# A change to a kernel

A Trainium2 kernel in raw Bass. Each change is traced through the code before it is run; then its result is given, and at the end why.

## The inputs

From the reference program:

~~~python
kernel_name = 'mk_xattn_ffn_d2_seqx_r4_1ad2f1'
~~~

The reference program's inputs, by name, type and shape:

~~~text
x: float32 [32, 256, 256]
ctx_768: float32 [32, 77, 192]
L0_xattn_Wq: float32 [256, 1024]
L0_xattn_Wk: float32 [192, 1024]
L0_xattn_Wv: float32 [192, 1024]
L0_xattn_Wo: float32 [1024, 256]
L0_xattn_bo: float32 [256]
L0_ffn_w_gate: int32 [768, 256]
L0_ffn_w_up: int32 [768, 256]
L0_ffn_w_down: int32 [256, 768]
L1_xattn_Wq: float32 [256, 1024]
L1_xattn_Wk: float32 [192, 1024]
L1_xattn_Wv: float32 [192, 1024]
L1_xattn_Wo: float32 [1024, 256]
L1_xattn_bo: float32 [256]
L1_ffn_rhs: float32 [256, 256]
~~~

## The kernel

This version passes the check below. Parts that the changes do not touch are left out, as marked.

~~~python
from contextlib import ExitStack
import numpy as np
import concourse.bass as bass
from concourse import mybir
ALU = mybir.AluOpType
ACT = mybir.ActivationFunctionType
F32 = mybir.dt.float32
F32R = mybir.dt.float32r
F16 = mybir.dt.float16
I32 = mybir.dt.int32
AX_X = mybir.AxisListType.X
P = 128
HEADS, DH = 16, 64
UNITS = 4
HPU = HEADS // UNITS
PPU = HPU // 2
EPS = 1e-5
INT8_MAX = 127.0
MAGIC = 1.5 * 2.0 ** 23
def xattn_ffn_kernel(nc, x, ctx, wq0, wk0, wv0, wo0, bo0, w_gate, w_up, w_down,
                     wq1, wk1, wv1, wo1, bo1, rhs, out):
    B, NQ, D = x.shape
    NK, DC = ctx.shape[1], ctx.shape[2]
    INNER = HEADS * DH
    HID = w_gate.shape[0]
    QT = NQ // P
    KT = D // P
    MT = INNER // P
    HC = HID // P
# ... lines 30 to 35 left out
    NB = 2 * B
    G_SCALE = 0.5 / INT8_MAX
    FFN_SCALE = 0.5 / INT8_MAX ** 3
    stack = ExitStack()
    with stack:
        def sb(name, shape, dt, where=stack):
            return where.enter_context(nc.sbuf_tensor(name, shape, dt))
        def sem(name):
            return stack.enter_context(nc.semaphore(name))
        keys_d = [nc.dram_tensor(f"keys_{l}", (2, MT, P, TOK), F16).ap() for l in range(2)]
        vals_d = [nc.dram_tensor(f"vals_{l}", (2, TOK, INNER), F16).ap() for l in range(2)]
        mid_d = nc.dram_tensor("mid_x", (B, NQ, D), F32).ap()
# ... lines 48 to 55 left out
        bo_b = [sb(f"bo_b{l}", [P, D], F32) for l in range(2)]
# ... lines 57 to 61 left out
        psum = stack.enter_context(nc.psum_tensor("psum", [P, 8, 512], F32))
# ... lines 63 to 358 left out
        x_in = sb("x_in", [P, QT, D], F32)
        x_res = sb("x_res", [P, QT, D], F32)
        xn = sb("xn", [P, QT, D], F32)
        xT_h = sb("xT_h", [P, KT, NQ], F32R)
        xT_l = sb("xT_l", [P, KT, NQ], F32R)
# ... lines 364 to 369 left out
        qT_h = sb("qT_h", [P, PPU, NQ], F16)
        qT_l = sb("qT_l", [P, PPU, NQ], F16)
        nmax = sb("nmax", [P, QT, HPU], F32)
        ex = sb("ex", [P, QT, HPU, NK], F32)
        den = sb("den", [P, QT, HPU], F32)
        rden = sb("rden", [P, QT, HPU], F32)
        pr = sb("pr", [P, QT, HPU, NK], F32)
        pT_h = sb("pT_h", [NK, HPU, NQ], F16)
        pT_l = sb("pT_l", [NK, HPU, NQ], F16)
        oT_h = sb("oT_h", [P, PPU, NQ], F32R)
        oT_l = sb("oT_l", [P, PPU, NQ], F32R)
        x1 = sb("x1", [P, QT, D], F32)
        st2 = sb("st2", [P, QT, 6], F32)
        mv2 = sb("mv2", [P, QT, 2], F32)
        rs2 = sb("rs2", [P, QT], F32)
        ve2 = sb("ve2", [P, QT], F32)
        x2 = sb("x2", [P, QT, D], F32)
        x2T_h = sb("x2T_h", [P, KT, NQ], F32R)
        x2T_l = sb("x2T_l", [P, KT, NQ], F32R)
        th = sb("th", [P, 2, NQ], F32)
        sg = sb("sg", [P, 2, NQ], F32)
        hf = sb("hf", [P, 2, NQ], F32)
        hT_h = sb("hT_h", [P, HC, NQ], F32R)
        hT_l = sb("hT_l", [P, HC, NQ], F32R)
        am = sb("am", [P, QT], F32)
        lsc = sb("lsc", [P, QT], F32)
        linv = sb("linv", [P, QT], F32)
        q_a = sb("q_a", [P, QT, D], F32)
        q_b = sb("q_b", [P, QT, D], F32)
        q_i = sb("q_i", [P, QT, D], F16)
        qiT = sb("qiT", [P, KT, NQ], F16)
        ya = sb("ya", [P, QT, D], F32)
        y = sb("y", [P, QT, D], F32)
        SC = psum[:, 0:2, 0:HPU * NK]
        PT = psum[0:NK, 2:4, :].rearrange("p b (h q) -> p b h q", q=NQ)
        OV = psum[:, 4, :].rearrange("p (a q) -> p a q", q=NQ)
        OA = psum[:, 5, :].rearrange("p (t d) -> p t d", d=D)
        RG = [psum[:, 6 + i, :].rearrange("p (a q) -> p a q", q=NQ) for i in range(2)]
        s_kb = [sem(f"s_kb{u}") for u in range(UNITS)]
        s_vb = [sem(f"s_vb{u}") for u in range(UNITS)]
        s_x, s_xr = sem("s_x"), sem("s_xr")
        s_y = sem("s_y")
        s_st, s_mv, s_ve, s_rs, s_xn = (sem(f"s_{a}") for a in ("st", "mv", "ve", "rs", "xn"))
        s_xt, s_xh, s_xl = sem("s_xt"), sem("s_xh"), sem("s_xl")
        s_q, s_qh, s_ql = sem("s_q"), sem("s_qh"), sem("s_ql")
        s_s, s_m, s_e = sem("s_s"), sem("s_m"), sem("s_e")
        s_den, s_r, s_p = sem("s_den"), sem("s_r"), sem("s_p")
        s_t, s_ph, s_pl = sem("s_t"), sem("s_ph"), sem("s_pl")
        s_pv, s_oh, s_ol = sem("s_pv"), sem("s_oh"), sem("s_ol")
        s_oa = sem("s_oa")
        s_xb, s_x1 = sem("s_xb"), sem("s_x1")
        s_st2, s_mv2, s_ve2, s_rs2, s_x2 = (sem(f"s_{a}") for a in ("st2", "mv2", "ve2", "rs2", "x2"))
        s_xt2, s_x2h, s_x2l = sem("s_xt2"), sem("s_x2h"), sem("s_x2l")
# ... lines 423 to 428 stand in the diff
        x_src = [x.rearrange("b (t p) d -> b p t d", p=P), mid_d.rearrange("b (t p) d -> b p t d", p=P)]
        y_dst = [mid_d.rearrange("b (t p) d -> b p t d", p=P), out.rearrange("b (t p) d -> b p t d", p=P)]
        def as_f16(bank):
# ... lines 432 to 447 stand in the diff
                def load_keys(u, at, l):
                    cols = bass.ds(at, NK)
                    for part in range(2):
                        for a in range(2):
                            src = keys_d[l][part, u * PPU:(u + 1) * PPU, a * DH:(a + 1) * DH].rearrange(
                                "m p k -> p m k")[:, :, cols]
                            sp.dma_start(kb[u][a * DH:(a + 1) * DH, part, :, a * NK:(a + 1) * NK],
                                         src).then_inc(s_kb[u], 16)
                def load_values(u, at, l):
                    src = vals_d[l].rearrange("r k c -> k r c")[bass.ds(at, NK), :,
                                                               u * HPU * DH:(u + 1) * HPU * DH]
                    sp.dma_start(vb[u][:, :, :], src).then_inc(s_vb[u], 16)
                def load_x(dst, s, b, l):
                    sp.dma_start(dst, batch_of(x_src[l], b)).then_inc(s, 16)
# ... lines 462 to 508 stand in the diff
            def _(pe):
                def turn(dst, src):
                    for k in range(KT):
                        for t in range(QT):
# ... lines 513 to 527 stand in the diff
                    pe.wait_ge(s_p, n + 1)
                    pe.wait_ge(s_pl, 2 * n)
                    for a in range(PPU):
                        for b in range(2):
                            for t in range(QT):
# ... lines 533 to 539 stand in the diff
                                 ((wq_h[l], xT_h), (wq_h[l], xT_l), (wq_l[l], xT_h))]
                        for q, (ww, xx, k) in enumerate(terms):
                            last = pe.matmul(o[:, a, :], ww[:, k, w], xx[:, k, :], start=(q == 0),
                                             stop=(q == len(terms) - 1))
                    last.then_inc(s_q, 1)
                def project(n, u, l):
                    pe.wait_ge(s_ol, n + 1)
                    for t in range(QT):
                        for a in range(PPU):
                            ts, k = slice(t * P, (t + 1) * P), u * PPU + a
                            for q, (oo, ww) in enumerate(((oT_h, wo_h[l]), (oT_l, wo_h[l]), (oT_h, wo_l[l]))):
                                first = u == 0 and t == 0 and a == 0 and q == 0
                                last = pe.matmul(OA[:, t, :], oo[:, a, ts], ww[:, k, :], start=first,
                                                 stop=(u == UNITS - 1 and a == PPU - 1 and q == 2),
                                                 skip_group_check=True)
                    if u == UNITS - 1:
# ... lines 556 to 562 stand in the diff
                            for b in range(2):
                                hd = 2 * a + b
# ... lines 565 to 571 stand in the diff
                            last = pe.matmul(o[:, a, :], w[:, k, c * P:(c + 1) * P], xx[:, k, :], start=(q == 0),
                                             stop=(q == len(terms) - 1))
                    last.then_inc(s_g, 1)
                def down(t, o):
                    terms = [(c, hh) for c in range(HC) for hh in (hT_h, hT_l)]
                    for q, (c, hh) in enumerate(terms):
                        last = pe.matmul(o[:, 0, :], hh[:, c, t * P:(t + 1) * P], wdT[:, c, :], start=(q == 0),
                                         stop=(q == len(terms) - 1))
                    last.then_inc(s_d, 1)
                def quantised(t, o):
                    for k in range(KT):
# ... lines 583 to 648 stand in the diff
                def high(dst, src):
                    return act.activation(dst, src, ACT.Copy)
                act.wait_ge(s_xt, 1)
# ... lines 652 to 707 stand in the diff
                def low(dst, src, hi):
                    if hi.dtype == F32R:
                        hi = hi.bitcast(F32)
                    return dve.tensor_tensor(dst, src, hi, ALU.subtract)
                def stats(src, st, s_done):
                    for t in range(QT):
                        dve.bn_stats(st[:, t, :], src[:, t, :]).then_inc(s_done, 1)
                def aggregate(st, mv, s_done):
                    for t in range(QT):
                        dve.bn_aggr(mv[:, t, :], st[:, t, :]).then_inc(s_done, 1)
                def normalise(dst, src, mv, rs, s_rs_, s_done, g):
                    dve.wait_ge(s_rs_, g + 1)
                    for t in range(QT):
                        dve.tensor_scalar(dst[:, t, :], src[:, t, :], mv[:, t, 0:1], rs[:, t:t + 1],
                                          ALU.subtract, ALU.mult).then_inc(s_done, 1)
                dve.wait_ge(s_x, 16)
                stats(x_in, st1, s_st)
                dve.wait_ge(s_st, QT)
                aggregate(st1, mv1, s_mv)
                normalise(xn, x_in, mv1, rs1, s_rs, s_xn, 0)
                dve.wait_ge(s_xh, 1)
# ... lines 729 to 846 stand in the diff
                for u in range(UNITS):
                    pool.memset(kb[u][:, :, :, :], 0.0).then_inc(s_kz, 1)
                def inverse_deviation(mv, ve, rs, s_mv_, s_ve_, s_rs_, g):
                    pool.wait_ge(s_mv_, QT * (g + 1))
                    pool.tensor_tensor(ve[:, :], mv[:, :, 1], eps[:, :], ALU.add).then_inc(s_ve_, 1)
# ... lines 852 to 880 stand in the diff
        'L1_xattn_Wo', 'L1_xattn_bo', 'L1_ffn_rhs']
_OUTS = [((32, 256, 256), 'float32')]
def kernel(**inputs):
# ... lines 884 to 889 left out
    for name in _INS:
        a = _np.ascontiguousarray(inputs[name])
        arrays[f"in_{name}_dram"] = a
        args.append(nc.dram_tensor(f"in_{name}_dram", a.shape, _mybir.dt.from_np(a.dtype), kind="ExternalInput").ap())
    for i, (shape, dtype) in enumerate(_OUTS):
        dt = _mybir.dt.from_np(_np.dtype(dtype))
        args.append(nc.dram_tensor(f"out_{i}_dram", shape, dt, kind="ExternalOutput").ap())
# ... lines 897 to 899 left out
~~~

## The check

Each version is built for the chip and then run in the instruction-level simulator with its race detector on. The run must end, and the outputs must be finite and agree with the reference within bounds. A version can fail by a data race, a semaphore race, a deadlock, NaN or inf, wrong values, a read of memory that it has not written, or a refusal by the build. The simulator fills memory that was never written with NaN and refuses most reads of bytes that still belong to an earlier tile.

## Change 1, to the kernel above

~~~diff
--- before.py
+++ after.py
@@ -423,6 +423,7 @@
         s_g, s_th, s_sg, s_hf, s_hh, s_hl = (sem(f"s_{a}") for a in ("g", "th", "sg", "hf", "hh", "hl"))
         s_d, s_yd = sem("s_d"), sem("s_yd")
         s_am, s_ls, s_li, s_qa, s_qb, s_qi = (sem(f"s_{a}") for a in ("am", "ls", "li", "qa", "qb", "qi"))
+        s_yq = sem("s_yq")
         s_qt, s_qe = sem("s_qt"), sem("s_qe")
         s_a1, s_ya = sem("s_a1"), sem("s_ya")
         s_kz = sem("s_kz")
@@ -432,16 +433,71 @@
             return bank[:, 0, :].bitcast(F16).rearrange("p (k q) -> p k q", q=NQ)
         def batch_of(ap, b):
             return ap[bass.ds(b, 1)].rearrange("o p t d -> (o p) t d")
+        def layer_of(g):
+            return None if g < 0 or g >= NB else g // B
+        def uses(l2, l1, l0, ln):
+            out = []
+            for u in range(UNITS):
+                if u == 0 and l2 == 1:
+                    out.append(("turned_q", 0))
+                if u == 2 and l2 == 0:
+                    out.append(("down", 1))
+                if u == 3 and l0 is not None and ln is not None:
+                    out.append(("turned_x", 0))
+                if u == 3 and l1 == 0:
+                    out.append(("turned_x2", 0))
+                if l0 is not None and (u < UNITS - 1 or ln is not None):
+                    out.append(("q", u))
+                if l2 == 0:
+                    out += [[("gu", 2), ("gu", 3), ("gu", 4)], [("gu", 5), ("down", 0)], [], []][u]
+                if l1 == 0 and u == 3:
+                    out += [("gu", 0), ("gu", 1)]
+                if l2 == 1 and u == 1:
+                    out += [("down", 0), ("down", 1)]
+            return out
+        def released(use, h, l2, l1):
+            kind, k = use
+            if kind == "q":
+                return s_ql, UNITS * h + k + 2
+            if kind == "turned_x":
+                return s_xl, h + 2
+            if kind == "turned_x2":
+                return s_x2l, h
+            if kind == "turned_q":
+                return s_qe, h - 1 - B
+            if kind == "gu":
+                return s_hf, HC * (h - 1 if k < 2 else h - 2) + k + 1
+            if l2 == 0:
+                return s_yd, QT * (h - 2) + k + 1
+            return s_ya, QT * (h - 2 - B) + k + 1
+        kinds = {}
+        ring = [(("turned_x", 0), -1), (("q", UNITS - 1), -1)]
+        place = 0
+        peeled = [0, 1, B - 1, B, B + 1, NB - 1, NB, NB + 1]
+        for h in range(NB + 2):
+            ls = tuple(layer_of(h + d) for d in (-2, -1, 0, 1))
+            plan, here = {}, []
+            for q, use in enumerate(uses(*ls)):
+                before = (ring + here)[-2]
+                plan[use] = ((place + q) % 2, before)
+                here.append((use, 0))
+            place += len(here)
+            ring = [(use, d - 1) for use, d in (ring + here)[-2:]]
+            kinds[h] = (ls, plan)
+        for loop in (range(2, B - 1), range(B + 2, NB - 1)):
+            assert all(kinds[h] == kinds[loop[0]] for h in loop)
         def bodies(eng, body):
-            body(0, None, 0, 0)
-            with eng.Fori(1, B - 1) as h:
-                body(h, 0, 0, 0)
-            body(B - 1, 0, 0, 1)
-            body(B, 0, 1, 1)
-            with eng.Fori(B + 1, NB - 1) as h:
-                body(h, 1, 1, 1)
-            body(NB - 1, 1, 1, None)
-            body(NB, 1, None, None)
+            def one(h, like):
+                ls, plan = kinds[like]
+                body(h, plan, like, *ls)
+            for first, last in ((2, B - 1), (B + 2, NB - 1)):
+                for h in range(first - 2, first):
+                    one(h, h)
+                with eng.Fori(first, last) as h:
+                    one(h, first)
+                one(last, last)
+            one(NB, NB)
+            one(NB + 1, NB + 1)
         with nc.Block() as block:
             @block.sync
             def _(sp):
@@ -462,47 +518,51 @@
                 def ready(e):
                     return e if isinstance(e, int) else sp.snap(e)
                 sp.sem_inc(s_y, 16)
+                load_x(x_in[:, :, :], s_x, 0, 0)
                 sp.wait_ge(s_kz, UNITS)
-                load_x(x_in[:, :, :], s_x, 0, 0)
                 for u in range(UNITS):
                     load_keys(u, 0, 0)
-                for u in range(UNITS - 1):
+                for u in range(UNITS - 2):
                     load_values(u, 0, 0)
-                def body(h, lt, lh, ln):
+                def body(h, plan, like, l2, l1, l0, ln):
                     n = UNITS * h
-                    if lt is not None:
-                        b_tail = ready(h - 1 - lt * B)
-                    if lh is not None:
-                        b_own = ready(h - lh * B)
-                        at_own = ready((h - lh * B) * NK)
+                    if l2 is not None:
+                        b_out = ready(h - 2 - l2 * B)
+                    if l0 is not None:
+                        b_own = ready(h - l0 * B)
+                        at_own = ready((h - l0 * B) * NK)
                     if ln is not None:
                         b_next = ready(h + 1 - ln * B)
                         at_next = ready((h + 1 - ln * B) * NK)
-                    if lh is not None:
-                        if lt is not None:
-                            sp.wait_ge(s_pv, n)
-                        load_values(UNITS - 1, at_own, lh)
                     for u in range(UNITS):
-                        if ln is not None:
+                        if l0 is not None and ln is not None:
                             if u == 0:
                                 if ln == 1:
                                     sp.wait_ge(s_y, 16 * (h + 3 - B))
                                 sp.wait_ge(s_xn, QT * (h + 1))
                                 load_x(x_in[:, :, :], s_x, b_next, ln)
+                        if l0 is not None and u < 2:
+                            if l1 is not None:
+                                sp.wait_ge(s_pv, n + u - 1)
+                            load_values(u + 2, at_own, l0)
+                        if l0 is not None and ln is not None:
                             sp.wait_ge(s_s, n + u + 1)
                             load_keys(u, at_next, ln)
-                            if u > 0:
-                                sp.wait_ge(s_pv, n + u)
-                                load_values(u - 1, at_next, ln)
-                        if u == 1 and lh is not None:
-                            if lh == 1:
+                            if u >= 2:
+                                sp.wait_ge(s_pv, n + u - 1)
+                                load_values(u - 2, at_next, ln)
+                        if u == 2 and l0 is not None:
+                            if l0 == 1:
                                 sp.wait_ge(s_y, 16 * (h + 2 - B))
-                            if lt is not None:
+                            if l1 is not None:
                                 sp.wait_ge(s_x1, h)
-                            load_x(x_res[:, :, :], s_xr, b_own, lh)
-                    if lt is not None:
-                        sp.wait_ge(s_yd, QT * (h + 1))
-                        sp.dma_start(batch_of(y_dst[lt], b_tail), y[:, :, :]).then_inc(s_y, 16)
+                            load_x(x_res[:, :, :], s_xr, b_own, l0)
+                        if u == 2 and l2 is not None:
+                            if l2 == 0:
+                                sp.wait_ge(s_yd, QT * (h - 1))
+                            else:
+                                sp.wait_ge(s_yq, h - 1 - B)
+                            sp.dma_start(batch_of(y_dst[l2], b_out), y[:, :, :]).then_inc(s_y, 16)
                 bodies(sp, body)
                 sp.wait_ge(s_y, 16 * (NB + 1))
             @block.tensor
@@ -513,15 +573,16 @@
                             last = pe.transpose(dst[:, k, t * P:(t + 1) * P], src[:, t, k * P:(k + 1) * P],
                                                 (ident if src.dtype == F32 else ident16)[:, :])
                     return last
-                def scores(n, u):
+                def scores(n, u, k_need):
                     pe.wait_ge(s_ql, n + 1)
-                    pe.wait_ge(s_e, n)
+                    pe.wait_ge(s_kb[u], k_need)
+                    if not (isinstance(n, int) and n == 0):
+                        pe.wait_ge(s_e, n)
                     for t in range(QT):
                         for a in range(PPU):
                             o = SC[:, t, a * 2 * NK:(a + 1) * 2 * NK]
                             ts = slice(t * P, (t + 1) * P)
-                            terms = [(qT_h, 0), (qT_h, 1), (qT_l, 0)]
-                            for q, (w, part) in enumerate(terms):
+                            for q, (w, part) in enumerate(((qT_h, 0), (qT_h, 1), (qT_l, 0))):
                                 last = pe.matmul(o, w[:, a, ts], kb[u][:, part, a, :], start=(q == 0), stop=(q == 2))
                     last.then_inc(s_s, 1)
                 def turn_probabilities(n):
@@ -533,7 +594,7 @@
                                 last = pe.transpose(PT[:, a, b, t * P:(t + 1) * P], pr[:, t, 2 * a + b, :],
                                                     ident[:, :])
                         last.then_inc(s_t, 1)
-                def queries(n, u, l, o):
+                def queries(u, l, o):
                     for a in range(PPU):
                         w = slice((u * PPU + a) * P, (u * PPU + a + 1) * P)
                         terms = [(ww, xx, k) for k in range(KT) for ww, xx in
@@ -556,7 +617,8 @@
                         last.then_inc(s_oa, 1)
                 def weigh_values(n, u, v_need):
                     pe.wait_ge(s_vb[u], v_need)
-                    pe.wait_ge(s_ol, n)
+                    if not (isinstance(n, int) and n == 0):
+                        pe.wait_ge(s_ol, n)
                     for a in range(PPU):
                         pe.wait_ge(s_pl, 2 * n + a + 1)
                         for q, (part, pp) in enumerate(((0, pT_h), (0, pT_l), (1, pT_h))):
@@ -565,7 +627,7 @@
                                 last = pe.matmul(OV[b * DH:(b + 1) * DH, a, :], vb[u][:, part, hd * DH:(hd + 1) * DH],
                                                  pp[:, hd, :], start=(q == 0), stop=(q == 2))
                     last.then_inc(s_pv, 1)
-                def gate_up(p, c, o):
+                def gate_up(c, o):
                     for a, w in ((0, wgT), (1, wuT)):
                         terms = [(k, xx) for k in range(KT) for xx in (x2T_h, x2T_l)]
                         for q, (k, xx) in enumerate(terms):
@@ -583,66 +645,59 @@
                         last = pe.matmul(o[:, 0, :], qiT[:, k, t * P:(t + 1) * P], rhs_q[:, k, :], start=(k == 0),
                                          stop=(k == KT - 1))
                     last.then_inc(s_a1, 1)
-                pe.sem_inc(s_yd, QT)
                 pe.wait_ge(s_xn, QT)
                 turn(RG[0], xn).then_inc(s_xt, 1)
                 pe.wait_ge(s_xl, 1)
-                queries(0, 0, 0, RG[1])
-                def body(h, lt, lh, ln):
+                queries(0, 0, RG[1])
+                def body(h, plan, like, l2, l1, l0, ln):
                     n = UNITS * h
-                    held = []
-                    def bank(s, value):
-                        if len(held) >= 2:
-                            pe.wait_ge(*held[-2])
-                        elif lt is not None:
-                            pe.wait_ge(s_yd, QT * h)
-                        held.append((s, value))
-                        return RG[(len(held) - 1) % 2]
-                    def next_queries(u):
-                        if lh is not None and (u < UNITS - 1 or ln is not None):
+                    def bank(*use):
+                        where, (before, d) = plan[use]
+                        ls = kinds[like + d][0] if like + d >= 0 else (None, None, None, 0)
+                        pe.wait_ge(*released(before, h + d, ls[0], ls[1]))
+                        return RG[where]
+                    for u in range(UNITS):
+                        own = l0 if u > 0 else l1
+                        two = l0 if u > 1 else l1
+                        if two is not None:
+                            weigh_values(n + u - 2, (u - 2) % UNITS, 16 * (h if u < 2 else h + 1))
+                        if l2 == 0 and u == 2:
+                            down(1, bank("down", 1))
+                        if ("turned_q", 0) in plan and u == 0:
+                            pe.wait_ge(s_qi, h - 1 - B)
+                            turn(as_f16(bank("turned_q", 0)), q_i).then_inc(s_qt, 1)
+                        if ("turned_x", 0) in plan and u == 3:
+                            pe.wait_ge(s_xn, QT * (h + 2))
+                            turn(bank("turned_x", 0), xn).then_inc(s_xt, 1)
+                        if l0 is not None:
+                            scores(n + u, u, 64 * (h + 1))
+                        if own is not None:
+                            turn_probabilities(n + u - 1)
+                        if l1 == 0 and u == 3:
+                            pe.wait_ge(s_x2, QT * h)
+                            turn(bank("turned_x2", 0), x2).then_inc(s_xt2, 1)
+                        if ("q", u) in plan:
                             if u == UNITS - 1:
                                 pe.wait_ge(s_xl, h + 2)
-                            queries(n + u + 1, (u + 1) % UNITS, lh if u < UNITS - 1 else ln,
-                                    bank(s_ql, n + u + 2))
-                    p = h - 1
-                    pf = p
-                    if lt == 1:
-                        pf = p - B
-                    for u in range(UNITS):
-                        own = lh if u > 0 else lt
-                        if lh is not None:
-                            pe.wait_ge(s_kb[u], 64 * (h + 1))
-                            scores(n + u, u)
-                        if own is not None:
-                            turn_probabilities(n + u - 1)
-                        if u == 2 and lt == 0:
-                            pe.wait_ge(s_x2, QT * (p + 1))
-                            turn(bank(s_x2l, pf + 1), x2).then_inc(s_xt2, 1)
-                        if u == 2 and lt == 1:
-                            pe.wait_ge(s_qi, pf + 1)
-                            turn(as_f16(bank(s_qe, pf + 1)), q_i).then_inc(s_qt, 1)
-                        next_queries(u)
-                        two_back = lh if u > 1 else lt
-                        if two_back is not None and not (lt is None and u < 2):
-                            project(n + u - 2, (u - 2) % UNITS, two_back)
-                        if own is not None:
-                            weigh_values(n + u - 1, (u - 1) % UNITS, 16 * ((h if u == 0 else h + 1)))
-                        if u == 2 and ln is not None and lh is not None:
-                            pe.wait_ge(s_xn, QT * (h + 2))
-                            turn(bank(s_xl, h + 2), xn).then_inc(s_xt, 1)
-                        if lt == 0 and u >= 2:
-                            if u == 2:
-                                pe.wait_ge(s_x2l, pf + 1)
-                            for c in (range(0, 3) if u == 2 else range(3, HC)):
-                                gate_up(p, c, bank(s_hf, HC * pf + c + 1))
-                            if u == 3:
-                                pe.wait_ge(s_hl, HC * (pf + 1))
-                                for t in range(QT):
-                                    down(t, bank(s_yd, QT * (p + 1) + t + 1))
-                        if lt == 1 and u == 3:
-                            pe.wait_ge(s_qe, pf + 1)
+                            queries((u + 1) % UNITS, l0 if u < UNITS - 1 else ln, bank("q", u))
+                        if two is not None:
+                            if u == 2 and l1 is not None:
+                                pe.wait_ge(s_x1, h)
+                            project(n + u - 2, (u - 2) % UNITS, two)
+                        if l2 == 0 and u < 2:
+                            for c in ((2, 3, 4), (5,))[u]:
+                                gate_up(c, bank("gu", c))
+                            if u == 1:
+                                pe.wait_ge(s_hl, HC * (h - 1))
+                                down(0, bank("down", 0))
+                        if l1 == 0 and u == 3:
+                            pe.wait_ge(s_x2l, h)
+                            gate_up(0, bank("gu", 0))
+                            gate_up(1, bank("gu", 1))
+                        if l2 == 1 and u == 1:
+                            pe.wait_ge(s_qe, h - 1 - B)
                             for t in range(QT):
-                                quantised(t, bank(s_ya, QT * pf + t + 1))
+                                quantised(t, bank("down", t))
                 bodies(pe, body)
             @block.scalar
             def _(act):
@@ -652,56 +707,65 @@
                 high(xT_h[:, :, :], RG[0]).then_inc(s_xh, 1)
                 act.wait_ge(s_q, 1)
                 high(qT_h[:, :, :], RG[1]).then_inc(s_qh, 1)
-                def body(h, lt, lh, ln):
-                    n, p = UNITS * h, h - 1
-                    pf = p - B if lt == 1 else p
-                    place = -1
-                    def bank():
-                        nonlocal place
-                        place += 1
-                        return RG[place % 2]
+                def body(h, plan, like, l2, l1, l0, ln):
+                    n = UNITS * h
+                    def bank(*use):
+                        return RG[plan[use][0]]
+                    def tanh_gate(c, k):
+                        act.wait_ge(s_g, k + 1)
+                        act.activation(th[:, c % 2, :], bank("gu", c)[:, 0, :], ACT.Tanh,
+                                       scale=G_SCALE).then_inc(s_th, 1)
+                    def high_hidden(c, k):
+                        act.wait_ge(s_hf, k + 1)
+                        high(hT_h[:, c, :], hf[:, c % 2, :]).then_inc(s_hh, 1)
                     for u in range(UNITS):
-                        own = lh if u > 0 else lt
-                        m = n + u - 1
+                        own = l0 if u > 0 else l1
+                        two = l0 if u > 1 else l1
+                        if two is not None:
+                            act.wait_ge(s_pv, n + u - 1)
+                            high(oT_h[:, :, :], OV).then_inc(s_oh, 1)
+                        if ("turned_x", 0) in plan and u == 3:
+                            act.wait_ge(s_xt, h + 2)
+                            high(xT_h[:, :, :], bank("turned_x", 0)).then_inc(s_xh, 1)
                         if own is not None:
-                            act.wait_ge(s_t, 2 * m + 1)
-                            high(pT_h[:, 0:2, :], PT[:, 0]).then_inc(s_ph, 1)
-                        if lh is not None:
+                            for a in range(PPU):
+                                act.wait_ge(s_t, 2 * (n + u - 1) + a + 1)
+                                high(pT_h[:, 2 * a:2 * a + 2, :], PT[:, a]).then_inc(s_ph, 1)
+                        if l1 == 0 and u == 3:
+                            act.wait_ge(s_xt2, h)
+                            high(x2T_h[:, :, :], bank("turned_x2", 0)).then_inc(s_x2h, 1)
+                        if l0 is not None:
                             act.wait_ge(s_m, n + u + 1)
                             for t in range(QT):
                                 for b in range(HPU):
                                     last = act.activation(ex[:, t, b, :], SC[:, t, b * NK:(b + 1) * NK], ACT.Exp,
-                                                          bias=nmax[:, t, b:b + 1])
+                                                          bias=nmax[:, t, b:b + 1], accum_out=den[:, t, b:b + 1])
                             last.then_inc(s_e, 1)
-                        if own is not None:
-                            act.wait_ge(s_t, 2 * m + 2)
-                            high(pT_h[:, 2:4, :], PT[:, 1]).then_inc(s_ph, 1)
-                        if u == 2 and lt == 0:
-                            act.wait_ge(s_xt2, pf + 1)
-                            high(x2T_h[:, :, :], bank()).then_inc(s_x2h, 1)
-                        if u == 2 and lt == 1:
-                            bank()
-                        if lh is not None and (u < UNITS - 1 or ln is not None):
+                        if ("q", u) in plan:
                             act.wait_ge(s_q, n + u + 2)
-                            high(qT_h[:, :, :], bank()).then_inc(s_qh, 1)
-                        if own is not None:
-                            act.wait_ge(s_pv, m + 1)
-                            high(oT_h[:, :, :], OV).then_inc(s_oh, 1)
-                        if u == 2 and ln is not None and lh is not None:
-                            act.wait_ge(s_xt, h + 2)
-                            high(xT_h[:, :, :], bank()).then_inc(s_xh, 1)
-                        if lt == 0 and u >= 2:
-                            for c in (range(0, 3) if u == 2 else range(3, HC)):
-                                k = HC * pf + c
-                                act.wait_ge(s_g, k + 1)
-                                act.activation(th[:, c % 2, :], bank()[:, 0, :], ACT.Tanh,
-                                               scale=G_SCALE).then_inc(s_th, 1)
-                                if c > 0:
-                                    act.wait_ge(s_hf, k)
-                                    high(hT_h[:, c - 1, :], hf[:, (c - 1) % 2, :]).then_inc(s_hh, 1)
-                            if u == 3:
-                                act.wait_ge(s_hf, HC * pf + HC)
-                                high(hT_h[:, HC - 1, :], hf[:, (HC - 1) % 2, :]).then_inc(s_hh, 1)
+                            high(qT_h[:, :, :], bank("q", u)).then_inc(s_qh, 1)
+                        if l1 == 1 and u == 3:
+                            act.wait_ge(s_li, h - B)
+                            for t in range(QT):
+                                act.activation(q_a[:, t, :], x2[:, t, :], ACT.Copy, scale=linv[:, t:t + 1],
+                                               bias=MAGIC).then_inc(s_qa, 1)
+                            act.wait_ge(s_qb, h - B)
+                            act.activation(q_i[:, :, :], q_b[:, :, :], ACT.Copy, bias=-MAGIC).then_inc(s_qi, 1)
+                        if l2 == 0 and u == 0:
+                            k = HC * (h - 2)
+                            for c in (2, 3, 4):
+                                tanh_gate(c, k + c)
+                                high_hidden(c - 1, k + c - 1)
+                        if l2 == 0 and u == 1:
+                            k = HC * (h - 2)
+                            tanh_gate(5, k + 5)
+                            high_hidden(4, k + 4)
+                            high_hidden(5, k + 5)
+                        if l1 == 0 and u == 3:
+                            k = HC * (h - 1)
+                            tanh_gate(0, k)
+                            tanh_gate(1, k + 1)
+                            high_hidden(0, k)
                 bodies(act, body)
             @block.vector
             def _(dve):
@@ -729,118 +793,113 @@
                 low(xT_l[:, :, :], RG[0], xT_h[:, :, :]).then_inc(s_xl, 1)
                 dve.wait_ge(s_qh, 1)
                 low(qT_l[:, :, :], RG[1], qT_h[:, :, :]).then_inc(s_ql, 1)
-                def body(h, lt, lh, ln):
-                    n, p = UNITS * h, h - 1
-                    pf = p - B if lt == 1 else p
-                    place = -1
-                    def bank():
-                        nonlocal place
-                        place += 1
-                        return RG[place % 2]
+                def body(h, plan, like, l2, l1, l0, ln):
+                    n = UNITS * h
+                    def bank(*use):
+                        return RG[plan[use][0]]
+                    def hidden(c, k):
+                        o = bank("gu", c)
+                        dve.wait_ge(s_th, k + 1)
+                        dve.scalar_tensor_tensor(out=sg[:, c % 2, :], in0=th[:, c % 2, :], scalar=1.0,
+                                                 in1=o[:, 0, :], op0=ALU.add, op1=ALU.mult).then_inc(s_sg, 1)
+                        dve.wait_ge(s_sg, k + 1)
+                        if c >= 2:
+                            dve.wait_ge(s_hl, k - 1)
+                        dve.tensor_tensor(hf[:, c % 2, :], o[:, 1, :], sg[:, c % 2, :], ALU.mult).then_inc(s_hf, 1)
+                    def out_rows(t):
+                        if t == 0:
+                            dve.wait_ge(s_y, 16 * (h - 1))
+                        dve.wait_ge(s_d, QT * (h - 2) + t + 1)
+                        dve.scalar_tensor_tensor(out=y[:, t, :], in0=bank("down", t)[:, 0, :], scalar=FFN_SCALE,
+                                                 in1=x1[:, t, :], op0=ALU.mult, op1=ALU.add).then_inc(s_yd, 1)
                     for u in range(UNITS):
-                        own = lh if u > 0 else lt
-                        m = n + u - 1
-                        if lh is not None:
+                        own = l0 if u > 0 else l1
+                        two = l0 if u > 1 else l1
+                        if two is not None:
+                            dve.wait_ge(s_oh, n + u - 1)
+                            low(oT_l[:, :, :], OV, oT_h[:, :, :]).then_inc(s_ol, 1)
+                        if l2 == 0 and u == 2:
+                            out_rows(1)
+                        if l1 is not None and u == 2:
+                            dve.wait_ge(s_oa, h)
+                            dve.wait_ge(s_xb, h)
+                            if l2 == 0:
+                                dve.wait_ge(s_yd, QT * (h - 1))
+                            elif l2 == 1:
+                                dve.wait_ge(s_yq, h - 1 - B)
+                            dve.tensor_tensor(x1[:, :, :], OA, x_res[:, :, :], ALU.add).then_inc(s_x1, 1)
+                        if l0 is not None:
                             dve.wait_ge(s_s, n + u + 1)
                             dve.tensor_reduce(nmax[:, :, :], SC.rearrange("p t (h k) -> p t h k", k=NK), AX_X,
                                               ALU.max, negate=True).then_inc(s_m, 1)
-                        if own is not None:
-                            dve.wait_ge(s_ph, 2 * m + 1)
-                            low(pT_l[:, 0:2, :], PT[:, 0], pT_h[:, 0:2, :]).then_inc(s_pl, 1)
-                        if u == 1 and lt is not None:
-                            dve.wait_ge(s_oa, p + 1)
-                            dve.wait_ge(s_xb, p + 1)
-                            dve.tensor_tensor(x1[:, :, :], OA, x_res[:, :, :], ALU.add).then_inc(s_x1, 1)
-                            dve.wait_ge(s_x1, p + 1)
-                            stats(x1, st2, s_st2)
-                            if lh is None:
-                                dve.wait_ge(s_st2, QT * (p + 1))
-                                aggregate(st2, mv2, s_mv2)
-                        if lh is not None:
-                            if u == 1 and lt is not None:
-                                dve.wait_ge(s_st2, QT * (p + 1))
-                            dve.wait_ge(s_e, n + u + 1)
-                            dve.tensor_reduce(den[:, :, :], ex[:, :, :, :], AX_X, ALU.add).then_inc(s_den, 1)
-                            dve.wait_ge(s_den, n + u + 1)
-                            dve.reciprocal(rden[:, :, :], den[:, :, :]).then_inc(s_r, 1)
-                            if u == 1 and lt is not None:
-                                aggregate(st2, mv2, s_mv2)
-                        if own is not None:
-                            dve.wait_ge(s_ph, 2 * m + 2)
-                            low(pT_l[:, 2:4, :], PT[:, 1], pT_h[:, 2:4, :]).then_inc(s_pl, 1)
-                        if u == 2 and lt == 0:
-                            dve.wait_ge(s_x2h, pf + 1)
-                            low(x2T_l[:, :, :], bank(), x2T_h[:, :, :]).then_inc(s_x2l, 1)
-                        if u == 2 and lt == 1:
-                            dve.wait_ge(s_qt, pf + 1)
-                            dve.tensor_copy(qiT[:, :, :], as_f16(bank())).then_inc(s_qe, 1)
-                        if lh is not None and (u < UNITS - 1 or ln is not None):
-                            dve.wait_ge(s_qh, n + u + 2)
-                            low(qT_l[:, :, :], bank(), qT_h[:, :, :]).then_inc(s_ql, 1)
-                        if u == 1 and lh is not None and ln is not None:
+                        if ("turned_x", 0) in plan and u == 3:
+                            dve.wait_ge(s_xh, h + 2)
+                            low(xT_l[:, :, :], bank("turned_x", 0), xT_h[:, :, :]).then_inc(s_xl, 1)
+                        if ("turned_q", 0) in plan and u == 0:
+                            dve.wait_ge(s_qt, h - 1 - B)
+                            dve.tensor_copy(qiT[:, :, :], as_f16(bank("turned_q", 0))).then_inc(s_qe, 1)
+                        for a in range(PPU):
+                            if own is not None:
+                                dve.wait_ge(s_ph, 2 * (n + u - 1) + a + 1)
+                                low(pT_l[:, 2 * a:2 * a + 2, :], PT[:, a],
+                                    pT_h[:, 2 * a:2 * a + 2, :]).then_inc(s_pl, 1)
+                            if a == 0 and l1 is not None and u == 2:
+                                dve.wait_ge(s_x1, h)
+                                stats(x1, st2, s_st2)
+                                dve.wait_ge(s_st2, QT * h)
+                        if l1 is not None and u == 2:
+                            aggregate(st2, mv2, s_mv2)
+                        if l0 is not None and ln is not None and u == 1:
                             dve.wait_ge(s_x, 16 * (h + 2))
                             stats(x_in, st1, s_st)
                             dve.wait_ge(s_st, QT * (h + 2))
-                        if own is not None:
-                            dve.wait_ge(s_oh, m + 1)
-                            low(oT_l[:, :, :], OV, oT_h[:, :, :]).then_inc(s_ol, 1)
-                        if u == 1 and lh is not None and ln is not None:
+                        if l1 == 0 and u == 3:
+                            dve.wait_ge(s_x2h, h)
+                            low(x2T_l[:, :, :], bank("turned_x2", 0), x2T_h[:, :, :]).then_inc(s_x2l, 1)
+                        if l0 is not None:
+                            dve.wait_ge(s_e, n + u + 1)
+                            dve.reciprocal(rden[:, :, :], den[:, :, :]).then_inc(s_r, 1)
+                        if l0 is not None and ln is not None and u == 1:
                             aggregate(st1, mv1, s_mv)
-                        if u == 2 and lh is not None and ln is not None:
+                        if ("q", u) in plan:
+                            dve.wait_ge(s_qh, n + u + 2)
+                            low(qT_l[:, :, :], bank("q", u), qT_h[:, :, :]).then_inc(s_ql, 1)
+                        if l0 is not None and ln is not None and u == 2:
                             normalise(xn, x_in, mv1, rs1, s_rs, s_xn, h + 1)
-                        if u == 1 and lt is not None:
-                            normalise(x2, x1, mv2, rs2, s_rs2, s_x2, p)
-                            if lt == 1:
-                                dve.wait_ge(s_x2, QT * (p + 1))
+                        if l1 is not None and u == 2:
+                            normalise(x2, x1, mv2, rs2, s_rs2, s_x2, h - 1)
+                            if l1 == 1:
+                                g = h - 1 - B
+                                dve.wait_ge(s_x2, QT * h)
                                 dve.tensor_reduce(am[:, :], x2[:, :, :], AX_X, ALU.max,
                                                   apply_absolute_value=True).then_inc(s_am, 1)
-                                dve.wait_ge(s_am, pf + 1)
+                                dve.wait_ge(s_am, g + 1)
                                 dve.tensor_scalar(lsc[:, :], am[:, :], 1e-12, 1.0 / INT8_MAX, ALU.max,
                                                   ALU.mult).then_inc(s_ls, 1)
-                                dve.wait_ge(s_ls, pf + 1)
+                                dve.wait_ge(s_ls, g + 1)
                                 dve.reciprocal(linv[:, :], lsc[:, :]).then_inc(s_li, 1)
-                                dve.wait_ge(s_li, pf + 1)
-                                for t in range(QT):
-                                    dve.tensor_scalar(q_a[:, t, :], x2[:, t, :], linv[:, t:t + 1], INT8_MAX,
-                                                      ALU.mult, ALU.min).then_inc(s_qa, 1)
-                                dve.wait_ge(s_qa, QT * (pf + 1))
-                                dve.tensor_scalar(q_b[:, :, :], q_a[:, :, :], -INT8_MAX, MAGIC, ALU.max,
-                                                  ALU.add).then_inc(s_qb, 1)
-                                dve.wait_ge(s_qb, pf + 1)
-                                dve.tensor_scalar(q_i[:, :, :], q_b[:, :, :], MAGIC, None,
-                                                  ALU.subtract).then_inc(s_qi, 1)
-                        if u == 2 and ln is not None and lh is not None:
-                            dve.wait_ge(s_xh, h + 2)
-                            low(xT_l[:, :, :], bank(), xT_h[:, :, :]).then_inc(s_xl, 1)
-                        if lt == 0 and u >= 2:
-                            for c in (range(0, 3) if u == 2 else range(3, HC)):
-                                k = HC * pf + c
-                                o = bank()
-                                dve.wait_ge(s_th, k + 1)
-                                dve.scalar_tensor_tensor(out=sg[:, c % 2, :], in0=th[:, c % 2, :], scalar=1.0,
-                                                         in1=o[:, 0, :], op0=ALU.add, op1=ALU.mult).then_inc(s_sg, 1)
-                                dve.wait_ge(s_sg, k + 1)
-                                if c >= 2:
-                                    dve.wait_ge(s_hl, k - 1)
-                                dve.tensor_tensor(hf[:, c % 2, :], o[:, 1, :], sg[:, c % 2, :],
-                                                  ALU.mult).then_inc(s_hf, 1)
-                            if u == 3:
-                                dve.wait_ge(s_y, 16 * (p + 1))
-                                for t in range(QT):
-                                    dve.wait_ge(s_d, QT * pf + t + 1)
-                                    dve.scalar_tensor_tensor(out=y[:, t, :], in0=bank()[:, 0, :], scalar=FFN_SCALE,
-                                                             in1=x1[:, t, :], op0=ALU.mult,
-                                                             op1=ALU.add).then_inc(s_yd, 1)
-                        if lt == 1 and u == 3:
+                        if l1 == 1 and u == 3:
+                            g = h - 1 - B
+                            dve.wait_ge(s_qa, QT * (g + 1))
+                            dve.tensor_scalar(q_b[:, :, :], q_a[:, :, :], MAGIC - INT8_MAX, MAGIC + INT8_MAX,
+                                              ALU.max, ALU.min).then_inc(s_qb, 1)
+                        if l2 == 0 and u == 0:
+                            k = HC * (h - 2)
+                            for c in (2, 3, 4):
+                                hidden(c, k + c)
+                        if l2 == 0 and u == 1:
+                            hidden(5, HC * (h - 2) + 5)
+                            out_rows(0)
+                        if l1 == 0 and u == 3:
+                            hidden(0, HC * (h - 1))
+                            hidden(1, HC * (h - 1) + 1)
+                        if l2 == 1 and u == 1:
+                            g = h - 2 - B
                             for t in range(QT):
-                                dve.wait_ge(s_a1, QT * pf + t + 1)
-                                dve.scalar_tensor_tensor(out=ya[:, t, :], in0=bank()[:, 0, :],
+                                dve.wait_ge(s_a1, QT * g + t + 1)
+                                dve.scalar_tensor_tensor(out=ya[:, t, :], in0=bank("down", t)[:, 0, :],
                                                          scalar=lsc[:, t:t + 1], in1=rhs_sb[:, :], op0=ALU.mult,
                                                          op1=ALU.mult).then_inc(s_ya, 1)
-                            dve.wait_ge(s_y, 16 * (p + 1))
-                            for t in range(QT):
-                                dve.wait_ge(s_ya, QT * pf + t + 1)
-                                dve.tensor_tensor(y[:, t, :], ya[:, t, :], x1[:, t, :], ALU.add).then_inc(s_yd, 1)
                 bodies(dve, body)
             @block.gpsimd
             def _(pool):
@@ -852,29 +911,42 @@
                     pool.wait_ge(s_ve_, g + 1)
                     pool.tensor_tensor(rs[:, :], ve[:, :], half_neg[:, :], ALU.pow).then_inc(s_rs_, 1)
                 inverse_deviation(mv1, ve1, rs1, s_mv, s_ve, s_rs, 0)
-                def body(h, lt, lh, ln):
-                    n, p = UNITS * h, h - 1
-                    pf = p - B if lt == 1 else p
+                def body(h, plan, like, l2, l1, l0, ln):
+                    n = UNITS * h
+                    def low_hidden(c, k):
+                        pool.wait_ge(s_hh, k + 1)
+                        pool.tensor_tensor(hT_l[:, c, :], hf[:, c % 2, :], hT_h[:, c, :].bitcast(F32),
+                                           ALU.subtract).then_inc(s_hl, 1)
                     for u in range(UNITS):
-                        if u == 1 and lt is not None:
-                            inverse_deviation(mv2, ve2, rs2, s_mv2, s_ve2, s_rs2, p)
-                        if lh is not None:
+                        if l0 is None and l1 is not None and u == 2:
+                            inverse_deviation(mv2, ve2, rs2, s_mv2, s_ve2, s_rs2, h - 1)
+                        if l0 is not None:
+                            if l1 is not None and u == 2:
+                                inverse_deviation(mv2, ve2, rs2, s_mv2, s_ve2, s_rs2, h - 1)
                             pool.wait_ge(s_r, n + u + 1)
-                            pool.wait_ge(s_t, 2 * (n + u))
+                            if not (isinstance(n, int) and n + u == 0):
+                                pool.wait_ge(s_t, 2 * (n + u))
                             r = rden[:, :, :].unsqueeze(3).to_broadcast([P, QT, HPU, NK])
                             pool.tensor_tensor(pr[:, :, :, :], ex[:, :, :, :], r, ALU.mult).then_inc(s_p, 1)
-                        if u == 1 and lh is not None and ln is not None:
+                        if u == 1 and l0 is not None and ln is not None:
                             inverse_deviation(mv1, ve1, rs1, s_mv, s_ve, s_rs, h + 1)
-                        if u == 3 and lh is not None:
-                            pool.wait_ge(s_xr, 16 * (h + 1))
-                            bias = bo_b[lh][:, :].unsqueeze(1).to_broadcast([P, QT, D])
+                        if u == 0 and l1 is not None:
+                            pool.wait_ge(s_xr, 16 * h)
+                            bias = bo_b[l1][:, :].unsqueeze(1).to_broadcast([P, QT, D])
                             pool.tensor_tensor(x_res[:, :, :], x_res[:, :, :], bias, ALU.add).then_inc(s_xb, 1)
-                        if lt == 0 and u >= 2:
-                            for c in (range(0, 2) if u == 2 else range(2, HC)):
-                                k = HC * pf + c
-                                pool.wait_ge(s_hh, k + 1)
-                                pool.tensor_tensor(hT_l[:, c, :], hf[:, c % 2, :], hT_h[:, c, :].bitcast(F32),
-                                                   ALU.subtract).then_inc(s_hl, 1)
+                        if l2 == 0 and u == 0:
+                            for c in (1, 2, 3):
+                                low_hidden(c, HC * (h - 2) + c)
+                        if l2 == 0 and u == 1:
+                            low_hidden(4, HC * (h - 2) + 4)
+                            low_hidden(5, HC * (h - 2) + 5)
+                        if l1 == 0 and u == 3:
+                            low_hidden(0, HC * (h - 1))
+                        if l2 == 1 and u == 1:
+                            g = h - 2 - B
+                            pool.wait_ge(s_y, 16 * (h - 1))
+                            pool.wait_ge(s_ya, QT * (g + 1))
+                            pool.tensor_tensor(y[:, :, :], ya[:, :, :], x1[:, :, :], ALU.add).then_inc(s_yq, 1)
                 bodies(pool, body)
 _INS = ['x', 'ctx_768', 'L0_xattn_Wq', 'L0_xattn_Wk', 'L0_xattn_Wv', 'L0_xattn_Wo', 'L0_xattn_bo',
         'L0_ffn_w_gate', 'L0_ffn_w_up', 'L0_ffn_w_down', 'L1_xattn_Wq', 'L1_xattn_Wk', 'L1_xattn_Wv',
~~~

### Trace

1. The hunks, in order.
   - `s_yq` is new.
   - `uses`, `released` and `kinds` plan the ring RG (banks 6, 7). `bodies` peels trips 0, 1, B-1, B, B+1, NB-1, NB, NB+1.
   - SP: `load_x` precedes the `s_kz` wait; value loads, x_res load and store move.
   - PE: `weigh_values` runs two units back; `down`, gate/up and turns move; the `s_yd` seed is gone.
   - ACT: `den` comes from `accum_out`; it writes q_a and q_i.
   - DVE: the den reduction goes; the tail moves to u=2, 3 and the next trip.
   - Pool: bias at u=0, low_hidden spread, layer-1 y with `s_yq`.
   Output shape gives B=32, NQ=D=256, QT=KT=2, NB=64; HC is 6, from `(2, 3, 4), (5,)` and gu 0..5.

2. Ring parity. Trip 0 has q0,q1,q2,turned_x,q3: 5 uses. Trip 1 (None,0,0,0) has 8, ending gu0,gu1. Trip 2 starts at place 13. Steady layer 0 has q0,gu2,gu3,gu4 / q1,gu5,down0 / down1,q2 / turned_x,turned_x2,q3,gu0,gu1: 14, even, with the same tail. Steady layer 1 has turned_q,q0 / q1,down0,down1 / q2 / turned_x,q3: 8, even; trip 33 also ends turned_x,q3. So the assert holds for 2..30 and 34..62. Program order in PE matches: down1 and turned_q come before `scores`, then turned_x2, q, gu, down.

3. Release values. The first use, q0 at trip 0, follows turned_x of trip -1: `s_xl, h + 2` = 1. q1 follows q3 of trip -1: `s_ql` 4·(-1)+3+2 = 1. Both are met by the prologue. At trip 10, q0 follows gu0 of trip 9: 6·8+1 = 49, the first hidden chunk of batch 8. turned_x follows down1 of the same trip: `QT * (h - 2) + k + 1` = 18; with the seed of QT removed, batches 0..8 give exactly 18. At trip 65 turned_q follows down0 of trip 64: `s_ya` 2·30+1 = 61, batch 62's first row tile. In the Fori, `like + d` may name trip 1 or 33, but those tails hold no down, so the layer argument is immaterial.

4. Does `den` race, now that ACT writes it? ACT waits `s_m, n + u + 1`; that reduction follows the previous reciprocal on DVE, a strict FIFO. The reciprocal waits `s_e`, on the last of the in-order activations. `ex` and `rden` are read by Pool for the previous unit; ACT has waited both `s_t` counts of unit n+u-1, which follow `s_p`. Closed.

5. Probabilities and OV. At unit u PE issues weigh(n+u-2). ACT waits `s_pv, n + u - 1` before it overwrites pT_h with unit n+u-1, so old readers are gone; DVE's pT_l follows `s_ph`. `turn_probabilities` waits `s_pl, 2 * n`, so banks 2 and 3 are drained. OV (bank 4) goes PE, ACT by `s_pv`, DVE by `s_oh`, PE by `s_ol`. oT overwrite follows project(n+u-3), earlier in the PE order; the Trainium skill has MATMULs start and complete in program order.

6. OA and x1. Unit 0 of batch h starts bank 5 at u=2, after `pe.wait_ge(s_x1, h)`. DVE forms x1 for batch h-1 at u=2 after `s_oa` h, which PE posts at u=1. Is old x1 still in use? For l2=0 `s_yd` 2(h-1), for l2=1 `s_yq` h-1-B are awaited. At trip 33 the row is l2=0, value 64, the whole of layer 0. At trip 34 it is `s_yq` 1, posted by Pool at u=1. No cycle: Pool needs `s_ya`, which DVE issues at u=1 after PE's two downs.

7. Values and keys. vb[u+2] is reloaded at u<2 after `s_pv, n + u - 1`, which is weigh of unit n+u-2, its last reader. At u≥2 vb[u-2] waits n+u-1, weigh of n+u-2 again. Needs: 16h for u<2 (units 2, 3 of the old batch) and 16(h+1) otherwise; both match. Keys reload after `s_s`, with four DMAs of 16 giving `64 * (h + 1)`; no second batch is in flight on that semaphore before the first is consumed.

8. x traffic. x_in reload waits `s_xn` QT(h+1). x_res reload waits `s_x1` h, and Pool's bias of that batch precedes it through `s_xb`. Store count: seed 16, so `s_y` 16(h-1) before y of batch h-2 means batch h-3 stored. Layer-1 load at h=31 waits 16·2: batch 0 stored at trip 2. End wait 16·65 counts 64 stores plus the seed. The early `load_x` touches x_in only, not kb.

9. Hidden chunks. hf[c%2] for c≥2 waits `s_hl, k - 1`, the chunk two back. For c=0, 1 there is no wait: could Pool still read chunk 4 or 5? PE's down waited `s_hl` 6(h-1) at u=1 and DVE's out_rows waited `s_d`; hidden(0) comes at u=3. Ordered. th[c%2]: gu2 and gu4 wait on gu1 and gu2, gu5 on gu4, so sg has consumed the slot before tanh. hT_h[0] is rewritten after out_rows(1), hence after both downs.

10. Deadlock walk, trip h, layer 0. u=0: hidden(3) needs low(1); ACT issues high(1) after tanh(2), Pool low(1) follows pr(n). u=1: down0 needs low 5, after Pool's inverse deviation, which needs DVE's aggregate, ahead of hidden(5). u=2: PE waits `s_x1` after scores, transposes and queries, which is all DVE needs. u=3: turned_x needs `s_xn` from u=2; q3 needs `s_xl`, and DVE meets scores(n+3) first, already issued. Nothing circles.

11. Quantising. ACT Copy with scale linv and bias 1.5·2^23 rounds in one fp32 multiply-add, as the Trainium skill gives for ScalarE. Clamping at MAGIC±127 and subtracting MAGIC yields integers within ±127, exact in f16. All operands are SBUF. linv, x2 and q_a reuse is ordered by DVE's `s_qa` wait; lsc is read by ya at u=1 before its rewrite at u=2. q_i's rewrite follows the old turn, by DVE's `s_qt` wait. ya reuse follows `s_yq` at the intervening x1.

12. Drain. Trip 64 has l0 None: weigh and project run at u<2, x1 and x2 at u=2, q_i at u=3; trip 65 turns, multiplies, stores batch 63 after `s_yq` 32. Waits for h=0 with value below one are guarded or skipped; `s_pl` at 0 is trivially true.

13. No fault remains. The riskiest new access is DVE's x1 overwrite while Pool may read old x1, closed by `dve.wait_ge(s_yq, h - 1 - B)`; the residual doubt lies in builder limits on the new expressions. The forecast is a pass.

Verdict before the run: it passes the check (chance of passing: 85 in 100).

### Result

The version passed the check.

## Why change 1 passed

A near version failed with a data race:

~~~text
RaceCondition: Single-core race (core 0)
WRITE(x1) without proper synchronization with prior op READ(x1) which is DVE instruction #346, but this WRITE is only synchronized with DVE instructions through #345.
Prior Instruction I-5688 : DVE TensorScalarPtr wait:S[s_d]>=R[DVE_tmp_5685] out=[dt.float32@y_set:[[512, 128], [1, 256]]] in=[dt.float32@psum_set+3584:[[4096, 128], [1, 256]], 0.00000024409497637892914, dt.float32@x1_set:[[512, 128], [1, 256]]] op0=AluOpType.mult reverse0=False op1=AluOpType.add reverse1=False apply_transpose=False is_tensor_scalar_addr=False is_scalar_tensor_tensor=True is_tensor_tensor_scan=False negate_second_output=False  update:S[s_yd]++1
[cut]
~~~

From that version to this one:

~~~diff
--- before.py
+++ after.py
@@ -824,5 +824,7 @@
                             dve.wait_ge(s_oa, h)
                             dve.wait_ge(s_xb, h)
-                            if l2 == 1:
+                            if l2 == 0:
+                                dve.wait_ge(s_yd, QT * (h - 1))
+                            elif l2 == 1:
                                 dve.wait_ge(s_yq, h - 1 - B)
                             dve.tensor_tensor(x1[:, :, :], OA, x_res[:, :, :], ALU.add).then_inc(s_x1, 1)
~~~

The place most easily broken is DVE's overwrite of x1 at u=2. `out_rows` of the batch before still adds x1 to form y, and in layer 0 both sit on the same engine, a few instructions apart. The line that holds is `dve.wait_ge(s_yd, QT * (h - 1))`: each row's `out_rows` posts `s_yd`, and two rows for each of batches 0 to h-2 make 2(h-1).

The near version waited only under `l2 == 1`, so layer 0 had no wait. Its message names a prior DVE read of x1, #346, with the write synchronized only through #345. That read writes y at offset 0 and takes PSUM at 3584 = 7·512, bank 7, so it is `out_rows(0)` of u=1. The write is the x1 `tensor_tensor`, the only instruction in the printed code that writes x1. `s_oa` and `s_xb` cover x_res and OA but not these reads.

The rule, from the message: program order on DVE does not order a later write after an earlier read; a wait or an explicit drain must. The Trainium skill agrees in kind: its VectorE page says DRAIN makes no same-engine read-after-write safe; it measures no write-after-read. Layer 1 has its own line, `s_yq`, because Pool reads x1 there. Chip behaviour of the near version: not run.

The trace in hindsight. The forecast was right. Step 6 decided it, naming both waits, 64 at trip 33 and `s_yq` 1 at trip 34. Step 13 ranks the Pool read first, but the near run broke on the `s_yd` branch, a DVE read.

Step 4 holds: ACT waits by `s_m` on a DVE instruction later than the reciprocal, and the message counts DVE instructions "through" a number; ACT's `s_t` waits, behind `s_p` and `s_r`, order `den` as well. False or short: step 11, "lsc is read by ya at u=1 before its rewrite at u=2", is program order only; `s_ya`, then Pool's `s_yq`, awaited before x1, closes it. Step 11 also credits DVE's `s_qa` wait for q_a reuse, but that wait comes before DVE reads q_a; ACT's `s_qb` wait orders the next rewrite. Step 10, "which is all DVE needs": before x1 DVE awaits `s_oh` and `s_d`, from `weigh_values` and `down(1)`, not the scores.

The pass settles the builder doubt of step 13.

To carry over. When a pipelined rewrite moves the overwrite of a reused buffer, list every reader of the old contents per layer branch, the same VectorE's included, and find a wait or an explicit drain that covers each reader before the write.
